# A change to a kernel

A Trainium2 kernel in raw Bass. Each change is traced through the code before it is run; then its result is given, and at the end why.

## The inputs

From the reference program:

~~~python
kernel_name = 'mk_adaln_d1_jaxref_r8_47ba79'
~~~

The reference program's inputs, by name, type and shape:

~~~text
L0_attn_x: float32 [2, 1024, 128]
L0_attn_Wq: float32 [128, 1024]
L0_attn_Wk: float32 [128, 256]
L0_attn_Wv: float32 [128, 256]
L0_attn_Wo: float32 [1024, 128]
L0_ffn_wqkv: float32 [2, 128, 1536]
L0_ffn_q_scale: float32 [2, 64]
L0_ffn_k_scale: float32 [2, 64]
L0_ffn_wo: float32 [2, 512, 128]
L0_ffn_ln_g: float32 [2, 128]
L0_ffn_ln_b: float32 [2, 128]
L0_ffn_w1: float32 [2, 128, 682]
L0_ffn_b1: float32 [2, 682]
L0_ffn_w2: float32 [2, 341, 128]
L0_ffn_b2: float32 [2, 128]
L0_c: float32 [2, 128]
L0_wmod: float32 [128, 768]
~~~

## The kernel

This version passes the check below. Parts that the changes do not touch are left out, as marked.

~~~python
import math
from contextlib import ExitStack
import concourse.bass as bass
import numpy as np
from concourse import mybir
F32 = mybir.dt.float32
F32R = mybir.dt.float32r
ALU = mybir.AluOpType
ACT = mybir.ActivationFunctionType
AX_X = mybir.AxisListType.X
P = 128
B, N, D = 2, 1024, 128
TB = N // P
T = B * TB
H, KV, HD = 16, 4, 64
PAIRS = H // 2
GROUP = H // KV
HEADS = B * H
QW, KW = H * HD, KV * HD
DEPTH, FH, WIN = 2, 8, 64
INNER = FH * HD
HID = int(D * 4 * 2 / 3)
HC = -(-HID // P)
HLAST = HID - (HC - 1) * P
EPS = 1e-5
BIG = 3e38
POOL_SUMS = (0, 1, 2, 4, 6)
DVE_SUMS = (3, 5, 7)
MLP_STEP, LAYER_STEPS = T + 3, 2 * T + 2
AHEAD = 2
def shape_constants():
# ... lines 32 to 35 left out
    cos, sin = np.cos(ang).astype(f), np.sin(ang).astype(f)
    rope = np.stack([np.concatenate([cos, cos], 1), np.concatenate([sin, -sin], 1)], 1)
# ... lines 38 to 40 left out
    scale = np.power(base[None, :].astype(np.float64), power[:, None].astype(np.float64))
    xc, xs = [], []
    for s in (8.0 * scale, 1.0 / scale):
        xc.append(np.concatenate([cos * s, cos * s], 1))
        xs.append(np.concatenate([sin * s, -sin * s], 1))
    xpos = np.stack([np.concatenate(xc, 1), np.concatenate(xs, 1)], 1).astype(f)
    start = 2.0 ** (-2.0 ** (-(math.log2(H) - 3)))
    slopes = np.array([start * start ** i for i in range(H)])
    far = np.arange(N) - (N - 1)
    bias = slopes[None, :, None] * far.reshape(TB, P).T[:, None, :]
# ... lines 51 to 56 left out
    return {
        "ident": np.eye(P, dtype=f),
        "rope": rope.astype(f),
        "xpos": xpos,
        "far": far.astype(f)[None, :],
        "slope": np.tile(slopes.astype(f)[None, :], (P, B)),
        "keybias": np.tile(bias.astype(f), (1, B, 1)),
        "mask": mask,
    }
def need(eng, sem, count):
    if count > 0:
        eng.wait_ge(sem, count)
def over_tiles(stages, tiles=T):
    for step in range(tiles + max(lag for _, lag in stages)):
        for fn, lag in stages:
            if 0 <= step - lag < tiles:
                fn(step - lag, (step - lag) % 2)
def adaln_block(nc, x, wq, wk, wv, wo, f_wqkv, f_qs, f_ks, f_wo, f_lg, f_lb, f_w1, f_b1, f_w2, f_b2,
# ... lines 75 to 81 stand in the diff
        def sb_in(ctx, side="left"):
            return lambda name, shape, dt=F32: ctx.enter_context(nc.sbuf_tensor(name, shape, dt, side=side))
        def sem(name):
            early_sems.append(nc.alloc_semaphore(name))
            return early_sems[-1]
        early_sems = []
        sb = sb_in(whole)
        psum = whole.enter_context(nc.psum_tensor("psum", [P, 8, 512], F32))
        def banks(a, n=1):
            return psum[:, a:a + n, :].rearrange("p b c -> p (b c)")
        X = sb("X", [P, T, D])
        XF = sb("XF", [P, T, D])
        ident = sb("ident", [P, P])
        rows = sb("rows", [P, B, 4, D])
        minus_half = sb("minus_half", [P, 2 * FH])
        cols = sb("cols", [P, B, 6])
        ga, sbr, cbr, gbr = range(4)
        wo_sb = sb("wo_sb", [P, PAIRS, D])
        fw_qkv = sb("fw_qkv", [P, DEPTH, 3 * INNER])
        fw_o = sb("fw_o", [P, DEPTH, FH // 2, D])
        fw_1 = sb("fw_1", [P, DEPTH, 2 * HID])
        fw_2 = sb("fw_2", [P, DEPTH, HC, D])
# ... lines 104 to 106 left out
        sb = sb_in(ahead, "right")
        QH = sb("QH", [P, 4, N], F32R)
# ... lines 109 to 113 left out
        V = sb("V", [P, 2, TB, HD])
# ... lines 115 to 119 left out
        ld_kv = [sem(f"ld_kv{s}") for s in range(2)]
        loaded_late = sem("loaded_late")
        late_loads = []
        def load_qa(sp, i, s):
            high, low = qa_d[i // H, i % H, 0:HD], qa_d[i // H, i % H, HD:P]
            for ch in range(2):
                rows, half = slice(HD * ch, HD * ch + HD), slice(TB // 2 * ch, TB // 2 * (ch + 1))
                sp.dma_start(QH[rows, s, :].bitcast(F32).rearrange("p (t c) -> p t c", c=P), high)\
                    .then_inc(ld_qa[s], 16)
                sp.dma_start(QL[rows, s, :].bitcast(F32).rearrange("p (t c) -> p t c", c=P), low[:, half])\
                    .then_inc(ld_qa[s], 16)
        def load_kv(sp, g, s):
            high, low = k_d[g // KV, g % KV, 0:HD], k_d[g // KV, g % KV, HD:P]
# ... lines 133 to 143 stand in the diff
            cT = sb("cT", [P, B])
            ec = sb("ec", [P, B])
            silu = sb("silu", [P, B])
# ... lines 147 to 163 stand in the diff
            ld_w = sem("ld_w")
            ld_mod = sem("ld_mod")
            ld_rope = sem("ld_rope")
            ec_done = sem("ec_done")
            silu_step = sem("silu_step")
            wide_done = sem("wide_done")
            mod_mm = sem("mod_mm")
            mod_step = sem("mod_step")
            const_step = sem("const_step")
            ln_step = sem("ln_step")
# ... lines 174 to 204 stand in the diff
                    sp.dma_start(cT[:, :], c.rearrange("b d -> d b")).then_inc(ld_c, 16)
                    sp.dma_start(wmod_sb[:, :], wmod).then_inc(ld_mod, 16)
                    sp.dma_start(X[:, 0:TB, :], x[0].rearrange("(t p) d -> p t d", p=P)).then_inc(ld_x[0], 16)
                    sp.dma_start(ident[:, :], ident_d).then_inc(ld_ident, 16)
                    sp.dma_start(w_sb[:, 0:QW], wq).then_inc(ld_w, 16)
                    sp.dma_start(w_sb[:, QW:QW + KW], wk).then_inc(ld_w, 16)
                    sp.dma_start(w_sb[:, QW + KW:], wv).then_inc(ld_w, 16)
                    sp.dma_start(rope[:, :, :, :], rope_d.rearrange("(t p) s d -> p t s d", p=P)).then_inc(ld_rope, 16)
                    sp.dma_start(X[:, TB:T, :], x[1].rearrange("(t p) d -> p t d", p=P)).then_inc(ld_x[1], 16)
                    def late(dst, src):
                        sp.dma_start(dst, src).then_inc(loaded_late, 16)
# ... lines 216 to 227 left out
                            b1 = f_b1[l, s * HID:(s + 1) * HID]
                            late(fb_1[:, l, s, 0:HC - 1], b1[0:(HC - 1) * P].rearrange("(j p) -> p j", p=P))
                            late(fb_1[0:HLAST, l, s, HC - 1:HC], b1[(HC - 1) * P:HID].rearrange("(p o) -> p o", o=1))
                    sp.dma_start(far[:, :], far_d[0].partition_broadcast(P)).then_inc(ld_const, 16)
                    sp.dma_start(slope[:, :], slope_d).then_inc(ld_const, 16)
# ... lines 233 to 272 stand in the diff
                    act.activation(ec[:, :], cT[:, :], ACT.Exp, scale=-1.0).then_inc(ec_done, 1)
                    def modulate(t, s):
# ... lines 275 to 305 stand in the diff
                    dve.tensor_scalar(ec[:, :], ec[:, :], 1.0, None, ALU.add).then_inc(silu_step, 1)
                    dve.wait_ge(silu_step, 1)
                    dve.wait_ge(ld_c, 16)
                    dve.reciprocal(ec[:, :], ec[:, :]).then_inc(silu_step, 1)
                    dve.wait_ge(silu_step, 2)
                    dve.tensor_tensor(silu[:, :], cT[:, :], ec[:, :], ALU.mult).then_inc(silu_step, 1)
                    dve.wait_ge(silu_step, 3)
                    for b in range(B):
                        dve.tensor_copy(silu_wide[:, b, :], silu[:, b:b + 1].to_broadcast([P, P])).then_inc(wide_done, 1)
                    dve.wait_ge(mod_mm, 1)
                    mod_ps = banks(7)[:, 0:6 * B].rearrange("p (m b) -> p m b", b=B)
                    dve.tensor_copy(cols[:, :, 0], mod_ps[:, 0, :]).then_inc(mod_step, 1)
                    dve.tensor_scalar(cols[:, :, 1], mod_ps[:, 1, :], 1.0, None, ALU.add).then_inc(mod_step, 1)
                    def make_rows(b, s):
                        dve.wait_ge(mod_mm, 2 + b)
                        ps = banks(4 + b).rearrange("p (m d) -> p m d", d=D)
                        gates = ps[:, 0:4:3, :]
                        dve.tensor_scalar(guard[:, b, 0, :, :], gates, 0.0, 2.0, ALU.is_ge, ALU.mult)\
# ... lines 324 to 326 left out
                        dve.scalar_tensor_tensor(guard[:, b, 1, :, :], gates, -1.0, guard[:, b, 1, :, :],
                                                 ALU.mult, ALU.max).then_inc(const_step, 1)
                        dve.wait_ge(const_step, 3 + 3 * b)
                        dve.scalar_tensor_tensor(rows[:, b, 0:4:3, :], guard[:, b, 0, :, :], -1.0,
                                                 guard[:, b, 1, :, :], ALU.add, ALU.mult).then_inc(mod_step, 1)
                        dve.tensor_copy(rows[:, b, 1, :], ps[:, 1, :]).then_inc(mod_step, 1)
                        dve.tensor_scalar(rows[:, b, 2, :], ps[:, 2, :], 1.0, None, ALU.add).then_inc(mod_step, 1)
# ... lines 334 to 376 stand in the diff
                    pe.wait_ge(silu_step, 3)
                    for m in range(6):
# ... lines 379 to 390 stand in the diff
                        pe.transpose(ps_x, xn[:, s, :], ident[:, :]).then_inc(xT_done, 1)
# ... lines 392 to 415 stand in the diff
        scale_row = fsb("scale_row", [P, DEPTH, 2, HD])
        ld_tab = whole.enter_context(nc.semaphore("ld_tab"))
        LD_TAB = 16 * 3
        def scale_tables(pool, l, a, b):
            tables = xpos[:, l, a:b].rearrange("p t s q d -> p (t s) (q d)")
            pool.wait_ge(ld_tab, LD_TAB * (l + 1))
            scales = scale_row[:, l].rearrange("p q d -> p (q d)")[:, None, :].to_broadcast([P, 2 * (b - a), 2 * HD])
            pool.tensor_tensor(tables, tables, scales, ALU.mult)
        mid = ExitStack()
        mv = fsb("mv_o", [P, T, 2])
        rstd = fsb("rstd_o", [P, T, 1])
        var_eps = fsb("var_eps_o", [P, T, 1])
        xf_done, res_step, rstd_done, eps_done, mod_step = (
            whole.enter_context(nc.semaphore(name)) for name in
            ("xf_done_o", "res_step", "rstd_done_o", "eps_done_o", "mod_step_o"))
        sb = sb_in(mid)
        OT = sb("OT", [P, B, PAIRS, TB, P])
        y = far[:, 0:2 * D].rearrange("p (s d) -> p s d", d=D)
        bn = sb("bn_o", [P, 2, 6])
        proj_done, ld_mask = (mid.enter_context(nc.semaphore(name)) for name in ("proj_done", "ld_mask"))
        EARLY = 4
        def projected(t):
            bank, n = (t // 4, t % 4) if t < TB else (2 + t % 4, (t - TB) // 4)
            return banks(bank)[:, n * D:(n + 1) * D]
        def project_out(pe, t):
            need(pe, res_step, 4 * (t - 4) + 1 if t >= TB + 4 else 0)
            for j in range(PAIRS):
                last = pe.matmul(projected(t), OT[:, t // TB, j, t % TB, :], wo_sb[:, j, :],
                                 start=(j == 0), stop=(j == PAIRS - 1))
            last.then_inc(proj_done, 1)
        def residual(dve, t):
            s = t % 2
            need(dve, proj_done, t // 4 * 4 + 4 if t < TB else t + 1)
            dve.tensor_tensor(y[:, s, :], projected(t), rows[:, t // TB, ga, :], ALU.mult).then_inc(res_step, 1)
            dve.wait_ge(res_step, 4 * t + 1)
            dve.tensor_tensor(X[:, t, :], X[:, t, :], y[:, s, :], ALU.add).then_inc(res_step, 1)
            dve.wait_ge(res_step, 4 * t + 2)
            dve.bn_stats(bn[:, s, :], X[:, t, :]).then_inc(res_step, 1)
            dve.wait_ge(res_step, 4 * t + 3)
            dve.bn_aggr(mv[:, t, :], bn[:, s, :]).then_inc(res_step, 1)
        def second_rstd(pool, t):
            need(pool, res_step, 4 * t + 4)
            pool.tensor_scalar(var_eps[:, t, :], mv[:, t, 1:2], EPS, None, ALU.add).then_inc(eps_done, 1)
            need(pool, eps_done, t + 1)
            need(pool, rstd_done, t)
            pool.tensor_tensor(rstd[:, t, :], var_eps[:, t, :], minus_half[:, 0:1], ALU.pow).then_inc(rstd_done, 1)
        def modulate_out(dve, t):
            s = t % 2
            need(dve, rstd_done, t + 1)
            need(dve, xf_done, t - 1)
            dve.tensor_scalar(xn[:, s, :], X[:, t, :], mv[:, t, 0:1], rstd[:, t, :], ALU.subtract, ALU.mult)\
                .then_inc(mod_step, 1)
            dve.wait_ge(mod_step, 2 * t + 1)
            dve.tensor_tensor(xn[:, s, :], xn[:, s, :], rows[:, t // TB, cbr, :], ALU.mult).then_inc(mod_step, 1)
        def shifted_out(dve, t):
            need(dve, mod_step, 2 * t + 2)
            dve.tensor_tensor(XF[:, t, :], xn[:, t % 2, :], rows[:, t // TB, sbr, :], ALU.add).then_inc(xf_done, 1)
        DQ = N // 4
        with ExitStack() as ph:
# ... lines 475 to 479 left out
            E = sb("E", [P, 4, N])
# ... lines 481 to 515 left out
            with nc.Block() as block:
                @block.sync
                def _(sp):
# ... lines 519 to 533 left out
                    def head(i):
                        need(sp, qk_done, TB * i)
                        if i % GROUP == 0 and i // GROUP + 1 < HEADS // GROUP:
                            need(sp, pv_done, TB * i)
                            if i // GROUP + 1 == KV:
                                need_landed(sp, 1)
                            load_kv(sp, i // GROUP + 1, (i // GROUP + 1) % 2)
                        if i + 3 < HEADS:
                            if i + 3 == H:
# ... lines 543 to 552 left out
                def _(pool):
                    def head(i):
                        s = i % 2
                        need(pool, den_mm, i - 1)
                        for n, k in enumerate(POOL_SUMS[1:]):
                            need(pool, exp_done, TB * i + k + 1)
                            need(pool, sum_p_done, NP * i + n)
                            first = E[:, POOL_SUMS[0], :] if n == 0 else sum_p[:, s, :]
                            pool.tensor_tensor(sum_p[:, s, :], first, E[:, k % 4, :], ALU.add)\
# ... lines 562 to 564 left out
                        pool.tensor_tensor(sum_p[:, s, :], sum_p[:, s, :], sum_d[:, s, :], ALU.add)\
                            .then_inc(sum_p_done, 1)
                    fills = ((ones[:, :], 1.0), (zero_wide, 0.0), (one_wide, 1.0))
                    for n, (dst, value) in enumerate(fills):
# ... lines 569 to 576 left out
                def _(act):
                    act.wait_ge(ld_const, 48)
                    def alibi_row(i, s):
                        need(act, max_done, TB * (i - 1))
                        act.activation(alibi[:, s, :], far[:, :], ACT.Identity,
                                       scale=slope[:, i:i + 1])\
                            .then_inc(alibi_done, 1)
                    def take_denominators(i):
                        need(act, den_mm, i + 1)
                        need(act, inv_done, 2 * i)
                        act.activation(den_sb[:, :], banks(den_bank(i))[:, 0:DQ], ACT.Copy)\
                            .then_inc(den_taken, 1)
                    def take_m(i, s):
                        need(act, m_turned, i + 1)
                        need(act, ld_m[s], 32 * (i // 2))
                        act.activation(mrow[:, s, :], banks(m_bank(i))[0:TB, 0:P], ACT.Copy).then_inc(mrow_done, 1)
                    def head(i):
                        for k in range(TB):
# ... lines 595 to 606 left out
                            act.activation(E[:, k % 4, :], scores(k % 2), ACT.Exp, bias=kb).then_inc(exp_done, 1)
# ... lines 608 to 612 left out
                    act.activation(one_rows[:, :], one_wide, ACT.Copy).then_inc(qm_filled, 1)
                    for s in range(2):
                        act.activation(QM[:, s, :], zero_wide, ACT.Copy).then_inc(qm_filled, 1)
# ... lines 616 to 622 left out
                def _(dve):
# ... lines 624 to 631 left out
                    def sum_step(i, s, n):
# ... lines 633 to 637 left out
                        first = E[:, DVE_SUMS[0] % 4, :] if n == 0 else sum_d[:, s, :]
                        dve.tensor_tensor(sum_d[:, s, :], first, E[:, k % 4, :], ALU.add).then_inc(sum_d_done, 1)
                    def invert(i, half):
                        need(dve, den_taken, i + 1)
                        need(dve, inv_out, 16 * i)
                        part = slice(half * DQ // 2, (half + 1) * DQ // 2)
                        dve.reciprocal(den_inv[:, part], den_sb[:, part]).then_inc(inv_done, 1)
# ... lines 645 to 678 left out
                def _(pe):
                    def max_step(i, k):
# ... lines 681 to 687 left out
                        for ch in range(2):
                            rows = slice(HD * ch, HD * ch + HD)
                            last = pe.matmul(banks(max_bank(i, k) + ch), QH[rows, s, k * P:(k + 1) * P],
                                             KH[rows, g, ch * 512:(ch + 1) * 512], start=True, stop=True)
                        last.then_inc(max_mm, 1)
                    def turn_m(i, s):
                        need(pe, max_done, TB * (i + 1))
                        pe.transpose(banks(m_bank(i))[0:TB, 0:P], M[:, s, :], ident[:, :]).then_inc(m_turned, 1)
                    def qk_step(i, k):
# ... lines 697 to 709 left out
                        for n, (key, query) in enumerate(terms):
                            for ch in range(2):
                                rows = slice(HD * ch, HD * ch + HD)
                                a = 512 * ch if query.shape[1] == N else 0
                                last = pe.matmul(scores(k % 2)[:, ch * 512:(ch + 1) * 512], key[rows], query[rows, a:a + 512],
                                                 start=(n == 0), stop=(n == len(terms) - 1))
                        last.then_inc(qk_done, 1)
                    def pv_step(i, k):
# ... lines 718 to 721 left out
                        for ch in range(2):
                            last = pe.matmul(banks(6 + i % 2)[HD * ch:HD * ch + HD, :], V[:, g, k, :],
                                             E[:, k % 4, ch * 512:(ch + 1) * 512], start=(k == 0), stop=(k == TB - 1))
                        last.then_inc(pv_done, 1)
                    def denominators(i, s):
                        pe.wait_ge(filled, 3)
                        need(pe, sum_p_done, NP * (i + 1))
                        for c in range(4):
                            last = pe.matmul(banks(den_bank(i))[32 * c:32 * c + 32, 0:DQ], ones[:, :],
                                             sum_p[:, s, c * DQ:(c + 1) * DQ], start=True, stop=True)
                        last.then_inc(den_mm, 1)
# ... lines 733 to 762 left out
                    pe.wait_ge(o_done, 2 * H)
# ... lines 764 to 771 left out
        with nc.Block() as block:
            @block.sync
            def _(sp):
# ... lines 775 to 784 left out
            def _(pool):
# ... lines 786 to 790 left out
            def _(pe):
# ... lines 792 to 794 left out
            def _(dve):
# ... lines 796 to 802 left out
        def sb(name, shape, dt=F32):
            if name not in buffers:
                buffers[name] = fsb(name, shape, dt)
            return buffers[name]
        def new_sem(name):
            return whole.enter_context(nc.semaphore(name))
        xn = fsb("xn_o", [P, 2, D])
# ... lines 810 to 812 left out
        before = {"xf_done": xf_done}
        for l in range(DEPTH):
            att_sems, attention = local_attention(l, psum, sb, new_sem, dict(before), XF, XA, XS, ident, minus_half,
                                                  fw_qkv, fw_o, xpos[:, l], mask)
            before.update(att_sems)
            mlp_sems, mlp = gated_mlp(l, psum, sb, new_sem, dict(before), X, XF, XA, XS, ident, minus_half, fw_1,
# ... lines 819 to 823 left out
        with nc.Block() as block:
            @block.sync
            def _(sp):
# ... lines 827 to 830 left out
            def _(pool):
                over_tiles(stages("gpsimd", pool))
            @block.scalar
            def _(act):
                over_tiles(stages("scalar", act))
            @block.vector
            def _(dve):
                over_tiles(stages("vector", dve))
            @block.tensor
            def _(pe):
                over_tiles(stages("tensor", pe))
def local_attention(l, psum, sb, new_sem, before, XF, XA, XS, ident, minus_half, fw_qkv, fw_o, xpos, mask):
    def banks(a, n=1):
        return psum[:, a:a + n, :].rearrange("p b c -> p (b c)")
    sems = {}
    def sem(name):
        sems[name] = new_sem(f"{name}_a{l}")
        return sems[name]
    NH = 2 * FH
    HR = 8
    hT = sb("hT_att", [P, HR, P + 1])
    raw = sb("raw_att", [P, 2, NH, HD])
# ... lines 853 to 856 left out
    t1 = sb("t1_att", [P, NH, HD])
    t2 = sb("t2_att", [P, 2, NH, HD])
    qk = sb("qk_att", [P, 2, NH, HD])
# ... lines 860 to 865 left out
    E = sb("E_att", [P, 2, FH, 2 * WIN])
    den = sb("den_att", [P, 2, FH])
    den_inv = sb("den_inv_att", [P, 2, FH])
    EN = sb("EN_att", [P, 2, FH, 2 * WIN])
# ... lines 870 to 875 left out
    raw_done = sem("raw_done")
# ... lines 877 to 880 left out
    sin_done = sem("sin_done")
    cos_done = sem("cos_done")
    sum_done = sem("sum_done")
# ... lines 884 to 901 left out
    ps_qk = banks(0, 2).rearrange("p (h d) -> p h d", d=HD)
# ... lines 903 to 918 left out
    def gpsimd(pool):
# ... lines 920 to 923 left out
        def sin_part(t, s):
            need(pool, sum_done, 2 * (t - 1))
            sin = xpos[:, t % TB, 1, :, :][:, :, None, :].to_broadcast([P, 2, FH, HD])
            pool.tensor_tensor(t2[:, s].rearrange("p (q h) d -> p q h d", q=2),
                               raw[:, s].rearrange("p (q h) d -> p q h d", q=2), sin, ALU.mult)\
                .then_inc(sin_done, 1)
# ... lines 930 to 937 left out
    def scalar(act):
# ... lines 939 to 945 left out
        def take_v(t, s):
# ... lines 947 to 963 left out
        def take_hT(t, s):
# ... lines 965 to 969 left out
            act.activation(hT[HD:P, t % HR, 0:1], hT[HD:P, (t - 1) % HR, P:P + 1], ACT.Copy,
                           scale=0.0 if t % TB == 0 else 1.0).then_inc(hT_done, 1)
            act.activation(hT[0:HD, t % HR, 0:P], ps_x[0:HD, :], ACT.Copy).then_inc(hT_done, 1)
            act.activation(hT[HD:P, t % HR, 1:P + 1], ps_x[HD:P, :], ACT.Copy).then_inc(hT_done, 1)
        def exponentials(t, s):
            need(act, norm_done, t - 1)
            for h in range(FH):
                need(act, max_done, FH * t + h + 1)
                act.activation(E[:, s, h, :], S[:, s, h, :], ACT.Exp, bias=nmax[:, s, h:h + 1],
                               scale=-1.0, accum_out=den[:, s, h:h + 1]).then_inc(exp_done, 1)
        def take_raw(t, s):
            need(act, qk_proj, t + 1)
            need(act, cos_done, t - 1)
            need(act, sin_done, t - 1)
            act.activation(raw[:, s], ps_qk, ACT.Copy).then_inc(raw_done, 1)
# ... lines 985 to 992 left out
    def vector(dve):
# ... lines 994 to 1025 left out
        def cos_part(t, s):
            need(dve, raw_done, t + 1)
            need(dve, sum_done, 2 * t)
            cos = xpos[:, t % TB, 0, :, :][:, :, None, :].to_broadcast([P, 2, FH, HD])
            dve.tensor_tensor(t1[:, :, :].rearrange("p (q h) d -> p q h d", q=2),
                              raw[:, s].rearrange("p (q h) d -> p q h d", q=2), cos, ALU.mult)\
                .then_inc(cos_done, 1)
# ... lines 1033 to 1043 left out
    def tensor(pe):
        def turn_qk(t, s):
# ... lines 1046 to 1050 left out
            for n in range(2):
                need(pe, eT_done, 2 * (t + SCORES - 1 - TURN_E) + n + 1)
                for j in range(4):
                    src = qk[:, s, 8 * n + 2 * j:8 * n + 2 * j + 2, :].rearrange("p h d -> p (h d)")
                    last = pe.transpose(banks(3 + n)[:, j * P:(j + 1) * P], src, ident[:, :])
                last.then_inc(qk_turned, 1)
        def project_out(t, s):
# ... lines 1058 to 1060 left out
            for j in range(FH // 2):
                last = pe.matmul(banks(2)[:, 0:D], oT[:, s, j, :], fw_o[:, l, j, :], start=(j == 0),
# ... lines 1063 to 1069 left out
        def project_qk(t, s):
            need(pe, hT_done, 3 * (t + 1))
            need(pe, raw_done, t)
            for n in range(2):
                last = pe.matmul(banks(n), hT[:, t % HR, 0:P], fw_qkv[:, l, n * INNER:(n + 1) * INNER],
                                 start=True, stop=True)
            last.then_inc(qk_proj, 1)
        def multiply_qk(t, s):
            need(pe, qkT_done, 3 * (t + 1))
            need(pe, max_done, FH * t)
            for h in range(FH):
                a = HD * (h % 2)
                for w in range(2):
                    last = pe.matmul(banks(5 + h % 2)[WIN * w:WIN * w + WIN, (h // 2) * P:(h // 2 + 1) * P],
# ... lines 1084 to 1119 left out
    def banks(a, n=1):
        return psum[:, a:a + n, :].rearrange("p b c -> p (b c)")
    sems = {}
    def sem(name):
        sems[name] = new_sem(f"{name}_m{l}")
        return sems[name]
    bn = sb("bn_mlp", [P, 2, 2, 6])
    mv = sb("mv_mlp", [P, 2, 2])
    rstd = sb("rstd_mlp", [P, 2, 1])
    var_eps = sb("var_eps_mlp", [P, 2, 1])
    xn = sb("xn_mlp", [P, 2, D])
    hT = sb("hT_mlp", [P, 2, P])
# ... lines 1132 to 1138 left out
    ln_step = sem("ln_step")
    rstd_done = sem("rstd_done")
    eps_done = sem("eps_done")
    xn_done = sem("xn_done")
# ... lines 1143 to 1160 left out
        def ln_rstd(t, s):
            need(pool, ln_step, 3 * t + 3)
            need(pool, xn_done, 2 * (t - 1))
            pool.tensor_scalar(var_eps[:, s, :], mv[:, s, 1:2], EPS, None, ALU.add).then_inc(eps_done, 1)
            need(pool, eps_done, t + 1)
            pool.tensor_tensor(rstd[:, s, :], var_eps[:, s, :], minus_half[:, 0:1], ALU.pow).then_inc(rstd_done, 1)
# ... lines 1167 to 1193 left out
        def ln_stats(t, s):
            need(dve, xn_done, 2 * (t - 1))
            dve.wait_ge(before["xa_done"], t + 1)
            dve.wait_ge(before[f"xs_in{t // TB}"], 16 * (2 * TB - 1))
            dve.bn_stats(bn[:, s, 0, :], XA[:, t, 0:D // 2]).then_inc(ln_step, 1)
            dve.bn_stats(bn[:, s, 1, :], XS[:, t, :]).then_inc(ln_step, 1)
            dve.wait_ge(ln_step, 3 * t + 2)
            dve.bn_aggr(mv[:, s, :], bn[:, s, :, :].rearrange("p a b -> p (a b)")).then_inc(ln_step, 1)
        def ln_apply(t, s):
            need(dve, rstd_done, t + 1)
            need(dve, x_turned, t - 1)
            for n, src in enumerate((XA[:, t, 0:D // 2], XS[:, t, :])):
                dve.tensor_scalar(xn[:, s, n * (D // 2):(n + 1) * (D // 2)], src, mv[:, s, 0:1], rstd[:, s, :],
                                  ALU.subtract, ALU.mult).then_inc(xn_done, 1)
# ... lines 1208 to 1271 left out
~~~

## The check

Each version is built for the chip and then run in the instruction-level simulator with its race detector on. The run must end, and the outputs must be finite and agree with the reference within bounds. A version can fail by a data race, a semaphore race, a deadlock, NaN or inf, wrong values, a read of memory that it has not written, or a refusal by the build. The simulator fills memory that was never written with NaN and refuses most reads of bytes that still belong to an earlier tile.

## Change 1, to the kernel above

~~~diff
--- before.py
+++ after.py
@@ -75,7 +75,7 @@
                 c, wmod, ident_d, rope_d, xpos_d, far_d, slope_d, keybias_d, mask_d, out):
     qa_d = nc.dram_tensor("qa_scratch", (B, H, P, TB, P), F32, kind="Internal").ap()
     k_d = nc.dram_tensor("k_scratch", (B, KV, P, TB, P), F32, kind="Internal").ap()
-    v_d = nc.dram_tensor("v_scratch", (B, KV, P, TB, HD), F32, kind="Internal").ap()
+    v_d = nc.dram_tensor("v_scratch", (B, P, TB, KW), F32, kind="Internal").ap()
     inv_d = nc.dram_tensor("inverse_scratch", (2, N), F32, kind="Internal").ap()
     with ExitStack() as whole:
         whole.enter_context(nc.allow_non_contiguous_dma(reason="a few columns of biases"))
@@ -133,11 +133,13 @@
             for dst, src in ((KH[0:HD], high), (KH[HD:P], high), (KL[0:HD], low), (KL[HD:P], low)):
                 sp.dma_start(dst[:, s, :].bitcast(F32).rearrange("p (t c) -> p t c", c=P), src)\
                     .then_inc(ld_kv[s], 16)
-            sp.dma_start(V[:, s, :, :], v_d[g // KV, g % KV]).then_inc(ld_kv[s], 16)
+            sp.dma_start(V[:, s, :, :], v_d[g // KV, :, :, g % KV * HD:(g % KV + 1) * HD]).then_inc(ld_kv[s], 16)
         with ExitStack() as ph:
             sb = sb_in(ph)
+            NBLK = (H + KV) // 2
             v_sb = sb("v_sb", [P, 2, KW])
-            tT = sb("tT", [P, 2, H + KV, P], F32R)
+            tH = sb("tH", [P, 2, NBLK, 2 * P], F32R)
+            tL = sb("tL", [P, 2, NBLK, 2 * P], F32R)
             w_sb = sb("w_sb", [P, QW + 2 * KW])
             rope = sb("rope_sb", [P, TB, 2, HD])
             wmod_sb = sb("wmod_sb", [P, 6 * D])
@@ -147,17 +149,15 @@
             silu_wide = sb("silu_wide", [P, B, P])
             guard = sb("guard", [P, B, 2, 2, D])
             bn = sb("bn", [P, 2, 6])
-            mv = sb("mv", [P, 2, 2])
-            rstd = sb("rstd", [P, 2, 1])
-            var_eps = sb("var_eps", [P, 2, 1])
+            mv = sb("mv", [P, T, 2])
+            rstd = sb("rstd", [P, T])
+            var_eps = sb("var_eps", [P, T])
+            shift = sb("shift", [P, T])
             xn = sb("xn", [P, 2, D])
             hT = sb("hT", [P, 2, P])
-            raw = sb("raw", [P, 2, H + KV, HD])
-            t1 = sb("t1", [P, H + KV, HD])
+            t1 = sb("t1", [P, 2, H + KV, HD])
             t2 = sb("t2", [P, 2, H + KV, HD])
             qk = sb("qk", [P, 2, H + KV, HD])
-            qs_ = sb("q_split", [P, 2, H, P], F32R)
-            ks_ = sb("k_split", [P, 2, KV, P], F32R)
             ld_x = [sem(f"ld_x{b}") for b in range(B)]
             ld_ident = sem("ld_ident")
             ld_c = sem("ld_c")
@@ -174,31 +174,43 @@
             rstd_done = sem("rstd_done")
             eps_done = sem("eps_done")
             half_set = sem("half_set")
+            shift_done = sem("shift_done")
             xn_done = sem("xn_done")
             xT_done = sem("xT_done")
             hT_done = sem("hT_done")
-            qkv_done = sem("qkv_done")
+            qk_mm = sem("qk_mm")
+            v_mm = sem("v_mm")
             v_copied = sem("v_copied")
-            raw_done = sem("raw_done")
             cos_done = sem("cos_done")
             sin_done = sem("sin_done")
             sum_done = sem("sum_done")
+            tr_done = sem("tr_done")
             high_done = sem("high_done")
             low_done = sem("low_done")
-            tr_done = sem("tr_done")
-            tr_copied = sem("tr_copied")
             v_out, t_out = ([[sem(f"{name}{b}{s}") for s in range(2)] for b in range(B)] for name in ("v_out", "t_out"))
-            def need_sent(eng, sems, count, t):
+            def need_v_sent(eng, t):
                 if t >= 2:
-                    eng.wait_ge(sems[(t - 2) // TB][t % 2], count * ((t - 2) % TB // 2 + 1))
+                    eng.wait_ge(v_out[(t - 2) // TB][t % 2], 16 * ((t - 2) % TB // 2 + 1))
+            def need_pair_sent(eng, t):
+                pair = t // 2 - 2
+                if pair >= 0:
+                    eng.wait_ge(t_out[pair // (TB // 2)][pair % 2], 128 * (pair % (TB // 2) // 2 + 1))
             def need_landed(eng, b):
                 for s in range(2):
-                    eng.wait_ge(t_out[b][s], 48 * (TB // 2))
+                    eng.wait_ge(t_out[b][s], 128 * (TB // 4))
                     eng.wait_ge(v_out[b][s], 16 * (TB // 2))
             ps_qk = banks(0, 3)[:, 0:QW + KW].rearrange("p (h d) -> p h d", d=HD)
             ps_v = banks(3)[:, 0:KW]
             ps_x = banks(7)[:, 0:P]
-            NTR = (H + KV) // 4
+            PARTS = ((0, 8), (8, H), (H, H + KV))
+            NPT = len(PARTS)
+            LN_BATCHES = ((0, 2), (2, TB), (TB, T))
+            def part(tensor, s, n, t):
+                a, b = PARTS[n]
+                return tensor[:, s, a // 2:b // 2, t % 2 * P:t % 2 * P + P]
+            def turned_part(n):
+                a, b = PARTS[n]
+                return banks(4 + n)[:, 0:(b - a) // 2 * P].rearrange("p (j c) -> p j c", c=P)
             with nc.Block() as block:
                 @block.sync
                 def _(sp):
@@ -233,40 +245,52 @@
                     sp.dma_start(keybias[:, :, :], keybias_d).then_inc(ld_const, 16)
                     def store_v(t, s):
                         need(sp, v_copied, t + 1)
-                        sp.dma_start(v_d[t // TB, :, :, t % TB, :].rearrange("g p d -> p g d"),
-                                     v_sb[:, s, :].rearrange("p (g d) -> p g d", d=HD)).then_inc(v_out[t // TB][s], 16)
+                        sp.dma_start(v_d[t // TB, :, t % TB, :], v_sb[:, s, :]).then_inc(v_out[t // TB][s], 16)
                     def first_heads(t, s):
-                        if t == TB + 2:
+                        if t == TB + 1:
                             need_landed(sp, 0)
                             load_kv(sp, 0, 0)
                             for i in range(3):
                                 load_qa(sp, i, i)
-                    def store_qk(t, s):
-                        for a in range(0, H, H // 2):
-                            need(sp, tr_copied, NTR * t + (a + H // 2) // 4)
-                            sp.dma_start(qa_d[t // TB, a:a + H // 2, :, t % TB, :].rearrange("h p c -> p h c"),
-                                         tT[:, s, a:a + H // 2, :].bitcast(F32)).then_inc(t_out[t // TB][s], 16)
-                        need(sp, tr_copied, NTR * (t + 1))
-                        sp.dma_start(k_d[t // TB, :, :, t % TB, :].rearrange("h p c -> p h c"),
-                                     tT[:, s, H:, :].bitcast(F32)).then_inc(t_out[t // TB][s], 16)
-                    over_tiles([(first_heads, 3), (store_qk, 3), (store_v, 0)])
+                    def store_pair(t, s):
+                        if t % 2 == 0:
+                            return
+                        b, pair = t // TB, t // 2
+                        tiles = slice(t % TB - 1, t % TB + 1)
+                        for done, tensor, row in ((high_done, tH, 0), (low_done, tL, HD)):
+                            for d, first, heads in ((qa_d, 0, H), (k_d, H, KV)):
+                                need(sp, done, NPT * t + (NPT if first else NPT - 1))
+                                for a in range(2):
+                                    sp.dma_start(d[b, a::2, row:row + HD, tiles, :].rearrange("j p t c -> p j (t c)"),
+                                                 tensor[HD * a:HD * a + HD, pair % 2, first // 2:(first + heads) // 2, :]
+                                                 .bitcast(F32)).then_inc(t_out[b][pair % 2], 16)
+                    over_tiles([(first_heads, 3), (store_pair, 3), (store_v, 2)])
                 @block.gpsimd
                 def _(pool):
-                    def ln_rstd(t, s):
-                        need(pool, ln_step, 2 * t + 2)
-                        need(pool, xn_done, t - 1)
-                        pool.tensor_scalar(var_eps[:, s, :], mv[:, s, 1:2], EPS, None, ALU.add).then_inc(eps_done, 1)
-                        need(pool, eps_done, t + 1)
-                        pool.tensor_tensor(rstd[:, s, :], var_eps[:, s, :], minus_half[:, 0:1], ALU.pow).then_inc(rstd_done, 1)
-                    def sin_part(t, s):
-                        pool.wait_ge(ld_rope, 16)
-                        need(pool, raw_done, t + 1)
-                        need(pool, sum_done, 2 * (t - 1))
-                        sin = rope[:, t % TB, 1, :][:, None, :].to_broadcast([P, H + KV, HD])
-                        pool.tensor_tensor(t2[:, s], raw[:, s], sin, ALU.mult).then_inc(sin_done, 1)
+                    def ln_rstd(n):
+                        a, b = LN_BATCHES[n]
+                        pool.wait_ge(ln_step, 2 * b)
+                        pool.tensor_scalar(var_eps[:, a:b], mv[:, a:b, 1], EPS, None, ALU.add).then_inc(eps_done, 1)
+                        pool.wait_ge(eps_done, n + 1)
+                        pool.tensor_tensor(rstd[:, a:b], var_eps[:, a:b], minus_half[:, 0:b - a], ALU.pow)\
+                            .then_inc(rstd_done, 1)
+                    def second_batch(t, s):
+                        if t == TB:
+                            ln_rstd(2)
+                    def rotated(t, s):
+                        need(pool, cos_done, NPT * (t + 1))
+                        need(pool, sin_done, NPT * (t + 1))
+                        need(pool, tr_done, NPT * (t - 1))
+                        m = HD // 2
+                        pool.tensor_tensor(qk[:, s, :, 0:m], t1[:, s, :, 0:m], t2[:, s, :, m:HD], ALU.add)\
+                            .then_inc(sum_done, 1)
+                        pool.tensor_tensor(qk[:, s, :, m:HD], t1[:, s, :, m:HD], t2[:, s, :, 0:m], ALU.add)\
+                            .then_inc(sum_done, 1)
                     pool.memset(minus_half[:, :], -0.5).then_inc(half_set, 1)
                     pool.wait_ge(half_set, 1)
-                    over_tiles([(ln_rstd, 0), (sin_part, 2)])
+                    for n in range(2):
+                        ln_rstd(n)
+                    over_tiles([(second_batch, 0), (rotated, 2)])
                 @block.scalar
                 def _(act):
                     act.wait_ge(ld_c, 16)
@@ -275,31 +299,27 @@
                         need(act, xT_done, t + 1)
                         if t == 0:
                             act.wait_ge(mod_step, 2)
-                        need(act, qkv_done, t - 1)
+                        need(act, v_mm, t - 1)
                         act.activation(hT[:, s, :], ps_x, ACT.Identity, bias=cols[:, t // TB, 0:1],
                                        scale=cols[:, t // TB, 1:2]).then_inc(hT_done, 1)
+                    def ln_apply(t, s):
+                        if t in (a for a, _ in LN_BATCHES):
+                            act.wait_ge(shift_done, 1 + [a for a, _ in LN_BATCHES].index(t))
+                        need(act, xT_done, t - 1)
+                        act.activation(xn[:, s, :], X[:, t, :], ACT.Identity, bias=shift[:, t:t + 1],
+                                       scale=rstd[:, t:t + 1]).then_inc(xn_done, 1)
                     def take_v(t, s):
-                        need(act, qkv_done, t + 1)
-                        need_sent(act, v_out, 16, t)
+                        need(act, v_mm, t + 1)
+                        need_v_sent(act, t)
                         act.activation(v_sb[:, s, :], ps_v, ACT.Copy).then_inc(v_copied, 1)
-                    def take_raw(t, s):
-                        need(act, qkv_done, t + 1)
-                        need(act, cos_done, t - 1)
-                        need(act, sin_done, t - 1)
-                        act.activation(raw[:, s], ps_qk, ACT.Copy).then_inc(raw_done, 1)
-                    def take_transposed(t, s):
-                        need_sent(act, t_out, 48, t)
-                        for g in range(NTR):
-                            need(act, tr_done, NTR * t + g + 1)
-                            act.activation(tT[:, s, 4 * g:4 * g + 4, :].rearrange("p h c -> p (h c)"),
-                                           banks(4 + (NTR * t + g) % 3), ACT.Copy).then_inc(tr_copied, 1)
                     def high_parts(t, s):
-                        need(act, sum_done, 2 * t + 2)
-                        need(act, tr_done, NTR * (t - 1))
-                        act.activation(qs_[:, s, :, 0:HD], qk[:, s, 0:H, :], ACT.Copy, scale=HD ** -0.5)\
-                            .then_inc(high_done, 1)
-                        act.activation(ks_[:, s, :, 0:HD], qk[:, s, H:, :], ACT.Copy).then_inc(high_done, 1)
-                    over_tiles([(high_parts, 4), (take_raw, 2), (take_v, 2), (modulate, 1), (take_transposed, 5)])
+                        if t % 2 == 0:
+                            need_pair_sent(act, t)
+                        for n in range(NPT):
+                            need(act, tr_done, NPT * t + n + 1)
+                            act.activation(part(tH, t // 2 % 2, n, t), turned_part(n), ACT.Copy,
+                                           scale=HD ** -0.5 if n < NPT - 1 else 1.0).then_inc(high_done, 1)
+                    over_tiles([(modulate, 1), (ln_apply, 0), (take_v, 2), (high_parts, 3)])
                 @block.vector
                 def _(dve):
                     dve.wait_ge(ec_done, 1)
@@ -334,43 +354,48 @@
                     def first_rows(t, s):
                         if t < B:
                             make_rows(t, s)
-                    def ln_stats(t, s):
-                        dve.wait_ge(ld_x[t // TB], 16)
-                        need(dve, xn_done, t - 1)
+                    def ln_stats(t):
+                        s = t % 2
                         dve.bn_stats(bn[:, s, :], X[:, t, :]).then_inc(ln_step, 1)
                         dve.wait_ge(ln_step, 2 * t + 1)
-                        dve.bn_aggr(mv[:, s, :], bn[:, s, :]).then_inc(ln_step, 1)
-                    def ln_apply(t, s):
-                        need(dve, rstd_done, t + 1)
-                        need(dve, xT_done, t - 1)
-                        dve.tensor_scalar(xn[:, s, :], X[:, t, :], mv[:, s, 0:1], rstd[:, s, :],
-                                          ALU.subtract, ALU.mult).then_inc(xn_done, 1)
-                    def cos_part(t, s):
+                        dve.bn_aggr(mv[:, t, :], bn[:, s, :]).then_inc(ln_step, 1)
+                    def ln_shift(n):
+                        a, b = LN_BATCHES[n]
+                        dve.wait_ge(rstd_done, n + 1)
+                        dve.scalar_tensor_tensor(shift[:, a:b], mv[:, a:b, 0], -1.0, rstd[:, a:b], ALU.mult, ALU.mult)\
+                            .then_inc(shift_done, 1)
+                    def stats_ahead(t, s):
+                        if t < TB:
+                            if t == 0:
+                                dve.wait_ge(ld_x[1], 16)
+                            ln_stats(TB + t)
+                        elif t == TB:
+                            ln_shift(2)
+                    def products(t, s):
                         dve.wait_ge(ld_rope, 16)
-                        need(dve, raw_done, t + 1)
-                        need(dve, sum_done, 2 * t)
-                        cos = rope[:, t % TB, 0, :][:, None, :].to_broadcast([P, H + KV, HD])
-                        dve.tensor_tensor(t1[:, :, :], raw[:, s], cos, ALU.mult).then_inc(cos_done, 1)
-                    def rotated(t, s):
-                        need(dve, cos_done, t + 1)
-                        need(dve, sin_done, t + 1)
-                        need(dve, high_done, 2 * (t - 1))
-                        need(dve, low_done, 2 * (t - 1))
-                        m = HD // 2
-                        dve.tensor_tensor(qk[:, s, :, 0:m], t1[:, :, 0:m], t2[:, s, :, m:HD], ALU.add)\
-                            .then_inc(sum_done, 1)
-                        dve.tensor_tensor(qk[:, s, :, m:HD], t1[:, :, m:HD], t2[:, s, :, 0:m], ALU.add)\
-                            .then_inc(sum_done, 1)
+                        need(dve, sum_done, 2 * (t - 1))
+                        for n, (a, b) in enumerate(PARTS):
+                            need(dve, qk_mm, NPT * t + n + 1)
+                            for out_, row, done in ((t1, 0, cos_done), (t2, 1, sin_done)):
+                                table = rope[:, t % TB, row, :][:, None, :].to_broadcast([P, b - a, HD])
+                                dve.tensor_tensor(out_[:, s, a:b, :], ps_qk[:, a:b, :], table, ALU.mult).then_inc(done, 1)
                     def low_parts(t, s):
-                        need(dve, high_done, 2 * t + 2)
-                        need(dve, tr_done, NTR * (t - 1))
-                        dve.scalar_tensor_tensor(qs_[:, s, :, HD:P], qk[:, s, 0:H, :], HD ** -0.5,
-                                                 qs_[:, s, :, 0:HD].bitcast(F32), ALU.mult, ALU.subtract)\
-                            .then_inc(low_done, 1)
-                        dve.tensor_tensor(ks_[:, s, :, HD:P], qk[:, s, H:, :],
-                                          ks_[:, s, :, 0:HD].bitcast(F32), ALU.subtract).then_inc(low_done, 1)
-                    over_tiles([(ln_apply, 1), (low_parts, 5), (rotated, 3), (ln_stats, 0), (first_rows, 1),
-                                (cos_part, 2)])
+                        if t % 2 == 0:
+                            need_pair_sent(dve, t)
+                        for n in range(NPT):
+                            need(dve, high_done, NPT * t + n + 1)
+                            dve.scalar_tensor_tensor(part(tL, t // 2 % 2, n, t), turned_part(n),
+                                                     HD ** -0.5 if n < NPT - 1 else 1.0,
+                                                     part(tH, t // 2 % 2, n, t).bitcast(F32), ALU.mult, ALU.subtract)\
+                                .then_inc(low_done, 1)
+                    dve.wait_ge(ld_x[0], 16)
+                    for t in range(2):
+                        ln_stats(t)
+                    ln_shift(0)
+                    for t in range(2, TB):
+                        ln_stats(t)
+                    ln_shift(1)
+                    over_tiles([(products, 2), (first_rows, 2), (low_parts, 3), (stats_ahead, 1)])
                 @block.tensor
                 def _(pe):
                     pe.wait_ge(ld_mod, 16)
@@ -379,12 +404,13 @@
                         last = pe.matmul(banks(7)[:, B * m:B * m + B], wmod_sb[:, m * D:(m + 1) * D],
                                          silu[:, :], start=True, stop=True)
                     last.then_inc(mod_mm, 1)
-                    pe.wait_ge(wide_done, B)
-                    for b in range(B):
-                        pe.matmul(banks(4 + b), silu_wide[:, b, :], wmod_sb[:, 2 * D:6 * D], start=True, stop=True)\
-                            .then_inc(mod_mm, 1)
                     pe.wait_ge(ld_ident, 16)
                     pe.wait_ge(mod_step, 2)
+                    def gate_rows(t, s):
+                        if t < B:
+                            pe.wait_ge(wide_done, B)
+                            pe.matmul(banks(4 + t), silu_wide[:, t, :], wmod_sb[:, 2 * D:6 * D], start=True, stop=True)\
+                                .then_inc(mod_mm, 1)
                     def x_transposed(t, s):
                         need(pe, xn_done, t + 1)
                         need(pe, hT_done, t)
@@ -392,24 +418,28 @@
                     def project(t, s):
                         pe.wait_ge(ld_w, 48)
                         need(pe, hT_done, t + 1)
-                        need(pe, raw_done, t)
+                        for n in range(2):
+                            need(pe, sin_done, NPT * (t - 1) + n + 1)
+                            need(pe, cos_done, NPT * (t - 1) + n + 1)
+                            pe.matmul(banks(n), hT[:, s, :], w_sb[:, n * 512:(n + 1) * 512], start=True, stop=True)\
+                                .then_inc(qk_mm, 1)
+                        need(pe, sin_done, NPT * t)
+                        need(pe, cos_done, NPT * t)
+                        pe.matmul(banks(2)[:, 0:KW], hT[:, s, :], w_sb[:, QW:QW + KW], start=True, stop=True)\
+                            .then_inc(qk_mm, 1)
                         need(pe, v_copied, t)
-                        for n in range(2):
-                            pe.matmul(banks(n), hT[:, s, :], w_sb[:, n * 512:(n + 1) * 512], start=True, stop=True)
-                        pe.matmul(banks(2)[:, 0:KW], hT[:, s, :], w_sb[:, QW:QW + KW], start=True, stop=True)
-                        pe.matmul(ps_v, hT[:, s, :], w_sb[:, QW + KW:], start=True, stop=True).then_inc(qkv_done, 1)
-                    def split_transposed(t, s):
-                        pe.wait_ge(mod_step, 2 + 3 * B)
-                        need(pe, low_done, 2 * t + 2)
-                        for g in range(NTR):
-                            need(pe, tr_copied, NTR * t + g - 2)
-                            for j in range(4):
-                                h = 4 * g + j
-                                src = qs_[:, s, h, :] if h < H else ks_[:, s, h - H, :]
-                                last = pe.transpose(banks(4 + (NTR * t + g) % 3)[:, j * P:(j + 1) * P], src.bitcast(F32),
-                                                    ident[:, :])
+                        pe.matmul(ps_v, hT[:, s, :], w_sb[:, QW + KW:], start=True, stop=True).then_inc(v_mm, 1)
+                    def transposed(t, s):
+                        if t == 0:
+                            pe.wait_ge(mod_step, 2 + 3 * B)
+                        need(pe, sum_done, 2 * (t + 1))
+                        for n, (a, b) in enumerate(PARTS):
+                            need(pe, low_done, NPT * (t - 1) + n + 1)
+                            for j in range((b - a) // 2):
+                                src = qk[:, s, a + 2 * j:a + 2 * j + 2, :].rearrange("p h d -> p (h d)")
+                                last = pe.transpose(turned_part(n)[:, j, :], src, ident[:, :])
                             last.then_inc(tr_done, 1)
-                    over_tiles([(project, 2), (x_transposed, 1), (split_transposed, 5)])
+                    over_tiles([(x_transposed, 1), (project, 2), (gate_rows, 2), (transposed, 3)])
         fsb = sb_in(whole)
         xpos = fsb("xpos_sb", [P, DEPTH, TB, 2, 2, HD])
         mask = fsb("mask_sb", [P, 2, 2 * WIN])
~~~

### Trace

Step 1. Hunks in order.
- `v_d` becomes (B, P, TB, KW); `load_kv` slices the columns of one kv head.
- `tT`, `qs_`, `ks_` and `raw` go; `tH`, `tL`, a two-slot `t1` and `shift` come. `mv`, `rstd` and `var_eps` become per-tile.
- Semaphores `shift_done`, `qk_mm`, `v_mm` are added; `qkv_done`, `raw_done`, `tr_copied` go. `need_pair_sent`, `PARTS`, `LN_BATCHES` and `turned_part` (banks 4 to 6) are new.
- SP: `store_pair` stores two tiles at a time; `first_heads` triggers at TB+1; `store_v` gets lag 2.
- Pool: `ln_rstd` in three batches, with the third inside `second_batch`; `rotated` moves here.
- ACT: `ln_apply` moves here; `high_parts` reads PSUM. Order is modulate 1, ln_apply 0, take_v 2, high_parts 3.
- DVE: statistics of tiles 0 to 7 run up front and those of 8 to 15 in `stats_ahead`; `products` reads PSUM; `low_parts` reads PSUM. Order is products 2, first_rows 2, low_parts 3, stats_ahead 1.
- PE: `gate_rows` moves into the loop; `transposed` turns pairs of heads.

Step 2. Space and shapes. Old `tT` 20480 B, `qs_` 16384 B and `ks_` 4096 B per partition make 40960; `tH` plus `tL` is 2 x 2 x 10 x 256 x 4 = 40960. `raw` frees 10240 and `t1` adds 5120, so this phase shrinks. `turned_part(n)` is 4, 4 and 2 blocks of 128 fp32, each within one 512-word bank.

Step 3. Is each new operand legal? `products` reads one PSUM input and the SBUF `rope`; `low_parts` reads one PSUM input and the SBUF `tH`. The Trainium skill's PSUM page allows VectorE one PSUM tensor input. Pool's `rotated` reads `t1` and `t2`, both in SBUF. ACT reads PSUM and writes SBUF. All allowed.

Step 4. Banks. Part (0,8) is bank 0, (8,16) bank 1, (16,20) bank 2. `project(t)` rewrites bank n after `need(pe, sin_done, NPT * (t - 1) + n + 1)` and the matching cos wait, so the DVE reads have ended. Banks 4 to 6: ACT reads first, DVE waits `high_done`, PE waits `low_done` before rewriting. Gate rows in banks 4 and 5 are read before `mod_step` reaches 8, which `transposed(0)` awaits. No collision remains here.

Step 5. Buffer reuse. `products(t)` awaits `sum_done` 2(t-1), so slot s of `t1` and `t2` was consumed by `rotated(t-2)`. `rotated(t)` awaits `tr_done` 3(t-1), so `qk` slot s has been turned. `bn` slot s: `bn_stats(t-1)` is followed by a wait for 2t-1, which covers `bn_aggr(t-2)`. `xn` slot s awaits `xT_done` t-1. `hT` slot s awaits `v_mm` t-1, whose matmul is the last of tile t-2. Each has a closing wait.

Step 6. First trips. The DVE preamble makes `ln_step` 4; Pool runs batch 0; `ln_shift(0)` gives `shift_done` 1. Tiles 2 to 7 bring `ln_step` to 16, then `shift_done` 2. Gate projections use banks 4 and 5 from `gate_rows(0)` and `(1)` at PE steps 2 and 3; `make_rows` runs at DVE steps 2 and 3, after `products`, whose matmuls precede on PE. `transposed(0)` at PE step 3 needs `mod_step` 8, reached at DVE step 3 before `low_parts(0)`. Step 3 runs through.

Step 7. A middle trip, step 4: ACT does modulate(3), ln_apply(4), take_v(2), high_parts(1). PE does x_transposed(3), project(2), transposed(1), needing `sum_done` 4 and `low_done` 1 to 3, from step 3's work. DVE does products(2), low_parts(1), stats_ahead(3). At step 7 high_parts(4) needs pair 0 stored: `t_out[0][0]` at 128, from eight DMAs of 16 in `store_pair(1)` at SP step 4. This closes too.

Step 8. The batch edge: does the third shift arrive when ACT asks for it? `ln_apply(8)` stands at ACT step 8, lag 0. Starts of `LN_BATCHES` are 0, 2, 8, so index 2 and `act.wait_ge(shift_done, 3)`. The only source of the third increment is `ln_shift(2)`, called in `stats_ahead` when `t == TB`; lag 1 puts it at DVE step 9. Before it, `dve.wait_ge(rstd_done, 3)` needs Pool's `ln_rstd(2)`, which waits `ln_step` 32. That count needs `ln_stats(15)`, in `stats_ahead(7)` at DVE step 8.

Step 9. What precedes `stats_ahead(7)` on DVE at step 8? The list order is products(6), first_rows, low_parts(5), stats_ahead(7). `low_parts(5)` waits `high_done` 3 x 5 + 1 = 16.

Step 10. Who gives `high_done` 16? `high_parts(5)`, lag 3, at ACT step 8. In the ACT list of that step it stands after `ln_apply(8)`: modulate(7), ln_apply(8), take_v(6), high_parts(5). When ACT reaches `ln_apply(8)`, the last high part was tile 4 at step 7, so `high_done` is 15.

Step 11. Close the cycle. ACT waits `shift_done` 3 with the count at 2. DVE waits `high_done` 16 with the count at 15, so `ln_stats(15)` is never issued and `ln_step` stays at 30. Pool waits at `second_batch(8)` for 32. Waits on an engine's own queue block everything after them, so no later instruction can help. Nothing else increments `shift_done` or `high_done`. The cycle depends on no timing.

Step 12. Could another place prevent it? Even with the statistics finished, `ln_shift(2)` at DVE step 9 follows `low_parts(6)`, needing `high_done` 19 from ACT step 9, so that wait would be circular as well. PE and SP only wait further behind. The omitted lines are constant fills, loads and part of `make_rows`, none of which can issue `ln_shift(2)`.

Step 13. Remaining places, briefly. `need_landed` asks 128 x 2 per slot, and four pairs per batch give two per slot, so 256 agrees. `store_v` writes row tile t % TB, and `load_kv` reads the matching columns. No earlier race or build rule was found in the printed lines.

Step 14. Weighing: the three-way wait among ACT at `ln_apply(8)`, DVE at `low_parts(5)` and Pool at `ln_rstd(2)` is met on every schedule. Nothing traced before it fails. The forecast is that the run stops in a deadlock at tile 8.

Verdict before the run: it deadlocks (chance of passing: 3 in 100).

### Result

The version deadlocked.

~~~text
DeadlockException: Deadlock detected!
simulate(): machine quiescent with 12 timeline(s) still parked — deadlock:
  Core 0: DVE waits for ACT, ACT waits for DVE.
  Core 0: DVE is stuck at I-750 (TensorScalarPtr, kernel.py:387): high_done (Sem136) is 15 and must be >= 16. ACT I-424 (Activation, kernel.py:320) would add 1, but comes 4 instructions after I-418, where ACT is stuck; 32 more instructions would add to it.
  Core 0: ACT is stuck at I-418 (EventSemaphore, just before kernel.py:309): shift_done (Sem125) is 2 and must be >= 3. DVE I-777 (TensorScalarPtr, kernel.py:365) would add 1, but comes 16 instructions after I-750, where DVE is stuck.
  Core 0: PL is stuck at I-274 (TensorScalarPtr, kernel.py:273): ln_step (Sem121) is 30 and must be >= 32. DVE I-755 (BNStats, kernel.py:359) would add 1, but comes 3 instructions after I-750, where DVE is stuck; 1 more instruction would add to it.
~~~

## Trying a fix

Steps 8 to 12 found it: ACT lacks `shift_done` 3, DVE `high_done` 16 and PL `ln_step` 32. Both `ln_stats(15)` and `ln_shift(2)` must precede `low_parts(5)`; putting `stats_ahead` first with lag 0 supplies that in one line.

~~~diff
--- before.py
+++ after.py
@@ -396,5 +396,5 @@
                         ln_stats(t)
                     ln_shift(1)
-                    over_tiles([(products, 2), (first_rows, 2), (low_parts, 3), (stats_ahead, 1)])
+                    over_tiles([(stats_ahead, 0), (products, 2), (first_rows, 2), (low_parts, 3)])
                 @block.tensor
                 def _(pe):
~~~

`ln_stats(15)` now falls in DVE step 7 and `ln_shift(2)` opens step 8. Pool reaches `ln_rstd(2)` after `rotated(5)`, whose products DVE issues in step 7, so no wait turns back on ACT. The order of statistics, the buffers and the counts stay the same. The remaining risk is a second fault past tile 8, in pair stores or the later loads, which the stopped run never exercised. Chance of passing: 84 in 100.

The patched version passed the check.

The run confirms that the check passes once `stats_ahead` leads DVE's list with lag 0; it shows nothing of a chip, where the patched version was not run. The patch cures the fault by order and keeps the whole change. On DVE's queue `products(6)` now stands behind `ln_shift(2)`, so behind Pool's `ln_rstd(2)`.

## Why change 1 failed

The deciding rule comes from the code and the message: an instruction behind an unmet wait on its own queue does not issue. Before the change, ACT took no wait on statistics of its own, and DVE's `ln_apply` stood ahead of `low_parts` in its list. A chip would hang too; the Trainium skill's page on debugging hangs lists unsatisfiable semaphore waits as a cause.

The trace in hindsight. The forecast was right. Steps 8 to 11 decided it and hold, and the message repeats their counts. It draws the cycle between DVE and ACT alone; Pool, which step 14 puts in a "three-way wait", is shown stuck behind DVE. Step 12 describes the omitted lines as fills, loads and part of `make_rows`; that list is too short, since lines are also left out of the later blocks and of `local_attention`, and it rests on unseen code. Its conclusion stands, as the message lists DVE I-777 as the source for the missing `shift_done`. The result bears out that steps 6 and 7 run through, since the counts reached tile 4's high parts. The patched version keeps the buffers and banks of steps 2 to 5 and passes, in the simulator only.

To carry over. When per-tile work is batched and moved between in-order engine queues, write out for the first tile of each batch the step of its wait and the step of its producer. Then check that nothing ahead of the producer on its queue needs, directly or through another engine, an instruction standing behind that wait.
